# A change to a kernel

A Trainium2 kernel in raw Bass. Each change is traced through the code before it is run; then its result is given, and at the end why.

## The inputs

From the reference program:

~~~python
kernel_name = 'mk_dlrm_tower_d1_rec_r8_1bae0b'
~~~

The reference program's inputs, by name, type and shape:

~~~text
r_dense_features: float32 [512, 128]
ids: int32 [512, 26]
tbl_0: float32 [1250, 128]
tbl_1: float32 [125000, 128]
tbl_2: float32 [12500, 128]
tbl_3: float32 [1000, 128]
tbl_4: float32 [12500, 128]
tbl_5: float32 [12500, 128]
tbl_6: float32 [1000, 128]
tbl_7: float32 [1250, 128]
tbl_8: float32 [1000, 128]
tbl_9: float32 [1250, 128]
tbl_10: float32 [12500, 128]
tbl_11: float32 [1250, 128]
tbl_12: float32 [12500, 128]
tbl_13: float32 [1000, 128]
tbl_14: float32 [12500, 128]
tbl_15: float32 [12500, 128]
tbl_16: float32 [1000, 128]
tbl_17: float32 [12500, 128]
tbl_18: float32 [12500, 128]
tbl_19: float32 [1000, 128]
tbl_20: float32 [1000, 128]
tbl_21: float32 [1000, 128]
tbl_22: float32 [1000, 128]
tbl_23: float32 [1000, 128]
tbl_24: float32 [1000, 128]
tbl_25: float32 [1000, 128]
W_top1: float32 [607, 512]
b_top1: float32 [512]
W_top2: float32 [512, 256]
b_top2: float32 [256]
W_top3: float32 [256, 1]
~~~

## The kernel

This version passes the check below. Lines that stand in the diff are not repeated here, as marked.

~~~python
import numpy as np
import concourse.bass as bass
from concourse import mybir
from contextlib import ExitStack
# ... lines 5 to 16 stand in the diff
NG = len(GATHERED)
# ... lines 18 to 29 stand in the diff
ZI = 9
ZC = F // ZI
# ... lines 32 to 80 stand in the diff
        def sb(name, shape, dt=F32):
            return ctx.enter_context(nc.sbuf_tensor(name, shape, dt))
        def bank(name):
            return ctx.enter_context(nc.psum_tensor(name, [128, 512], F32))
# ... lines 85 to 95 stand in the diff
        gram_sb = sb("gram_sb", [128, F, GRP])
        zfull = sb("zfull", [128, ZROWS, GRP])
        z = sb("z", [128, ZC * ZK])
        zT = sb("zT", [ZK, ZC, 128])
        w1z_sb = sb("w1z_sb", [ZK, ZC, H1])
        w1d_sb = sb("w1d_sb", [128, 2, H1])
        w2_sb = sb("w2_sb", [128, N1, H2])
        small = sb("small", [128, N2 + N1 + N2])
        w3_sb, b1_sb, b2_sb = small[:, 0:N2], small[:, N2:N2 + N1], small[:, N2 + N1:]
        h1 = sb("h1", [128, N1, 128])
# ... lines 106 to 162 stand in the diff
            sp.dma_start(w3_sb, w3).then_inc(small_in, 16)
            sp.dma_start(b1_sb, b1).then_inc(small_in, 16)
            sp.dma_start(b2_sb, b2).then_inc(small_in, 16)
            sp.wait_ge(y_ready, TILES)
            sp.dma_start(out, y[:, :]).then_inc(y_out, 16)
            sp.wait_ge(y_out, 16)
        @block.gpsimd
        def _(pool):
            nc.gpsimd.iota(rowno[:, :], [[1, R]], base=0, channel_multiplier=R,
                           allow_small_or_imprecise_dtypes=True).then_inc(rowno_ready, 1)
            nc.gpsimd.memset(ident[:, :], 0.0).then_inc(ident_zero, 1)
            pool.wait_ge(ident_zero, 1)
            nc.gpsimd.affine_select(out=ident[:, :], in_=ident[:, :], compare_op=ALU.not_equal, fill=1.0, base=0,
                                    pattern=[[-1, 128]], channel_multiplier=1).then_inc(ident_ready, 1)
            pool.wait_ge(gids_in, 16)
            for q in range(TILES * NC_T):
                t, (lo, hi) = q // NC_T, CHUNKS[q % NC_T]
                if q >= XG_RING:
                    pool.wait_ge(flipped, FLIPS["chunk", q - XG_RING])
                for s in range(lo, hi):
                    n = t * NG + s - 1
                    pool.indirect_dma_start(xg[:, q % XG_RING, s - lo, :], None, tables[s - 1],
                                            bass.IndirectOffsetOnAxis(ap=gids[:, n:n + 1], axis=0)
# ... lines 186 to 290 stand in the diff
                    dve.wait_ge(prod_out_dve, t + 1)
# ... lines 292 to 297 stand in the diff
                elif kind == "fold":
# ... lines 299 to 338 stand in the diff
                    if FLIPS[step] > 2:
                        pe.wait_ge(flip_out, FLIPS[step] - 2)
                    for s in range(lo, hi):
                        done = nc.tensor.transpose(flip[FLIPS[step] % 2][:, 128 * (s - lo):128 * (s - lo) + 128],
# ... lines 343 to 403 stand in the diff
    i0, i1 = np.triu_indices(F, k=1)
    row = {(a, b): D + n for n, (a, b) in enumerate(zip(i0.tolist(), i1.tolist()))}
    rows = []
    for c in range(ZC):
        for k in range(NPAIR):
            for i in range(ZI):
                a, b = SLOTS[ZI * c + i], SLOTS[(ZI * c + i + 1 + k) % F]
                rows.append(row[min(a, b), max(a, b)])
    return np.array(rows)
def kernel(**inputs):
    import concourse.bacc as _bacc
# ... lines 415 to 421 stand in the diff
        one[i, :ROWS[f]] = a[f"tbl_{f}"]
    W1 = a["W_top1"]
    w1z = W1[pair_rows()]
# ... lines 425 to 431 stand in the diff
    arrays["w2"] = a["W_top2"].reshape(N1, 128, H2).transpose(1, 0, 2)
    arrays["w3"] = a["W_top3"].reshape(N2, 128).T
    arrays["b1"] = a["b_top1"].reshape(N1, 128).T
    arrays["b2"] = a["b_top2"].reshape(N2, 128).T
    arrays = {n: np.ascontiguousarray(v) for n, v in arrays.items()}
    nc = _bacc.Bacc("TRN2", target_bir_lowering=False, num_devices=1)
    ap = {n: nc.dram_tensor(n, v.shape, _mybir.dt.from_np(v.dtype), kind="ExternalInput").ap()
          for n, v in arrays.items()}
    out = nc.dram_tensor("out", (1, B), _mybir.dt.float32, kind="ExternalOutput").ap()
    build(nc, [ap[f"table_{f}"] for f in GATHERED], *(ap[n] for n in (
        "onehot_tables", "gather_ids", "onehot_ids", "dense", "w1z", "w1d", "w2", "w3", "b1", "b2")), out)
    r = _run(nc, [arrays], core_ids=[0])
    return r.results[0]["out"].reshape(B, 1)
~~~

## The check

Each version is built for the chip and then run in the instruction-level simulator with its race detector on. The run must end, and the outputs must be finite and agree with the reference within bounds. A version can fail by a data race, a semaphore race, a deadlock, NaN or inf, wrong values, a read of memory that it has not written, or a refusal by the build. The simulator fills memory that was never written with NaN and refuses most reads of bytes that still belong to an earlier tile.

## Change 1, to the kernel above

~~~diff
--- before.py
+++ after.py
@@ -5,12 +5,14 @@
 F32 = mybir.dt.float32
 F32R = mybir.dt.float32r
 I32 = mybir.dt.int32
+I16 = mybir.dt.int16
 ALU = mybir.AluOpType
 ACT = mybir.ActivationFunctionType
 B, D, NT = 512, 128, 26
 ROWS = [1250, 125000, 12500, 1000, 12500, 12500, 1000, 1250, 1000, 1250, 12500, 1250, 12500, 1000,
         12500, 12500, 1000, 12500, 12500, 1000, 1000, 1000, 1000, 1000, 1000, 1000]
-N_ONEHOT = 10
+N_ONEHOT = 12
+PAIRS = N_ONEHOT // 2
 SMALL = [f for f in range(NT) if ROWS[f] == 1000]
 ONEHOT = SMALL[len(SMALL) - N_ONEHOT:]
 GATHERED = [f for f in range(NT) if f not in ONEHOT]
@@ -18,12 +20,15 @@
 F = NT + 1
 SLOTS = [0] + [f + 1 for f in GATHERED + ONEHOT]
 TILES = B // 128
+LAST = TILES - 1
 CHUNK = 4
 CHUNKS = [(c, min(c + CHUNK, NG + 1)) for c in range(1, NG + 1, CHUNK)]
 NC_T = len(CHUNKS)
 R = 8
 GRP = 32
 HALF = GRP // 2
+PIECES = 4
+PJ = HALF // PIECES
 PAD = 5
 NPAIR = F // 2
 ZROWS = F + NPAIR
@@ -32,49 +37,85 @@
 ZK = ZI * NPAIR
 H1, H2 = 512, 256
 N1, N2 = H1 // 128, H2 // 128
-COST = {"onehot": 39, "chunk": 5, "gram": 20, "dense": 10, "fold": 5, "top1": 30, "top2": 18, "top3": 5}
-GATHER_COST, FIRST_GATHER, START = 12.5, 50, 57
+COST = {"single": 0.46, "onehot": 0.92, "chunk": 0.5, "gram": 0.5, "dense": 0.5, "fold": 0.4, "top1": 1.36,
+        "top2": 0.9, "top3": 0.5}
+START, PAIR, FIRST_GATHER, GATHER = 8.5, 7.4, 7.5, 1.3
 def schedule():
-    steps, now = [], START
-    def add(*step):
+    steps, done = [], {}
+    now = START
+    def landed(q):
+        tile, c = divmod(q, NC_T)
+        return FIRST_GATHER + GATHER * (tile * NG + CHUNKS[c][1] - 1)
+    def ready(step):
+        kind, t = step[0], step[1]
+        if kind == "chunk":
+            return landed(t)
+        if kind == "gram":
+            flips = [done["chunk", q] + 0.9 for q in range(NC_T * t, NC_T * (t + 1))]
+            free = done["gram", t - 1, step[2], PIECES - 1] + 0.8 if t else 0
+            return max(flips + [free, done["onehot", PAIRS - 1, R - 1] + 2.6])
+        if kind == "dense":
+            return done["top2", t - 1, step[2]] + 0.8 if 0 < t < LAST else done["onehot", PAIRS - 1, R - 1] + 2.6
+        if kind == "fold":
+            return done["gram", t, 1, PIECES - 1] + 3.9
+        if kind == "top1":
+            return done["fold", t] + 0.9
+        if kind == "top2":
+            return done["top1", t, 1] + 1.0
+        if kind == "top3":
+            return done["top2", t, 1] + 0.7
+    def run(step):
         nonlocal now
         steps.append(step)
         now += COST[step[0]]
-    def next_chunk():
-        return sum(s[0] == "chunk" for s in steps)
-    def gathered(q):
-        tile, c = divmod(q, NC_T)
-        return FIRST_GATHER + 22 + GATHER_COST * (tile * NG + CHUNKS[c][1] - 1)
-    def add_chunk(tile):
-        q = next_chunk()
-        if q < NC_T * min(tile + 1, TILES) and gathered(q) <= now:
-            add("chunk", q)
-    for i in range(N_ONEHOT):
-        add("onehot", i)
-        add_chunk(1)
-    for t in range(TILES):
-        rest = [(s, t - 1) for s in ("fold", "top1", "top2", "top3")] if t else []
-        while (q := next_chunk()) < NC_T * (t + 1):
-            if gathered(q) <= now or not rest:
-                now = max(now, gathered(q))
-                add("chunk", q)
-            else:
-                add(*rest.pop(0))
-        for step in rest:
-            add(*step)
-        for h in range(2):
-            add("gram", t, h)
-            add_chunk(t + 1)
-        add("dense", t)
-        add_chunk(t + 1)
-    for s in ("fold", "top1", "top2", "top3"):
-        add(s, TILES - 1)
+        done[step] = now
+    chunks = list(range(NC_T * TILES))
+    for p in range(PAIRS):
+        for step in [("single", i, j) for i in range(2) for j in range(R)] if p == 0 else [("onehot", p, j) for j in range(R)]:
+            if chunks and len(chunks) > NC_T * (TILES - 2) and landed(chunks[0]) + 0.5 <= now:
+                run(("chunk", chunks.pop(0)))
+            if p:
+                now = max(now, START + PAIR * p + 0.9 * step[2])
+            run(step)
+    mlps = [[("dense", t, 0), ("dense", t, 1), ("fold", t), ("top1", t, 0), ("top1", t, 1), ("top2", t, 0), ("top2", t, 1),
+             ("top3", t)] for t in range(TILES)]
+    order = [s[0] for s in mlps[0]]
+    grams = [("gram", t, h, k) for t in range(TILES) for h in range(2) for k in range(PIECES)]
+    def may(step):
+        kind, t = step[0], step[1]
+        if kind == "chunk":
+            return not any(g[1] < t // NC_T - 1 for g in grams)
+        if kind == "gram":
+            return (all(("chunk", q) in done for q in range(NC_T * (t + 1)))
+                    and (t < 1 or ("fold", t - 1) in done or step[2:] != (1, PIECES - 1)))
+        if kind == "dense":
+            return t == 0 or t == LAST and ("gram", t, 1, PIECES - 1) in done or ("top2", t - 1, 1) in done
+        if kind == "fold":
+            return ("gram", t, 1, PIECES - 1) in done and (t == 0 or ("top1", t - 1, 1) in done)
+        if kind == "top1":
+            return ("fold", t) in done and ("dense", t, 1) in done and (t == 0 or ("top2", t - 1, 1) in done)
+        if kind == "top2":
+            return ("top1", t, 1) in done and (t == 0 or ("top3", t - 1) in done)
+        return ("top2", t, 1) in done
+    while chunks or grams or any(mlps):
+        heads = ([("chunk", chunks[0])] if chunks else []) + grams[:1] + [m[0] for m in mlps if m]
+        heads = [s for s in heads if may(s)]
+        soon = min(max(now, ready(s)) for s in heads)
+        step = next(s for s in heads if max(now, ready(s)) <= soon)
+        now = max(now, ready(step))
+        run(step)
+        if step[0] == "chunk":
+            chunks.pop(0)
+        elif step[0] == "gram":
+            grams.pop(0)
+        else:
+            mlps[step[1]].pop(0)
     return steps
 STEPS = schedule()
 FLIPS = {step: n + 1 for n, step in enumerate(x for x in STEPS if x[0] == "chunk")}
-XG_RING = 10
-OH_RING = 16
-TAB_RING = 3
+XG_RING = 6
+OH_RING = 8
+IDS_RING = 3
 WARM_UP = 8
 def build(nc, tables, onehot_tables, gather_ids, onehot_ids, dense, w1z, w1d, w2, w3, b1, b2, out):
     with ExitStack() as ctx:
@@ -85,11 +126,11 @@
         def sem(name):
             return ctx.enter_context(nc.semaphore(name))
         xT = sb("xT", [128, TILES, 128 * F + PAD])
-        tab = sb("tab", [128, TAB_RING, R, D])
-        tab_ids = sb("tab_ids", [128, TAB_RING, B], I32)
-        th = sb("th", [128, 2, R, D], F32R)
-        tl = sb("tl", [128, 2, R, D], F32R)
-        oh = sb("oh", [128, OH_RING, B], F32R)
+        tab = sb("tab", [128, 2, 2, R, D])
+        tab_ids = sb("tab_ids", [128, IDS_RING, 2 * B], I16)
+        th = sb("th", [128, 2, 2, R, D], F32R)
+        tl = sb("tl", [128, 2, 2, R, D], F32R)
+        oh = sb("oh", [128, OH_RING, 2 * B], F32R)
         xg = sb("xg", [128, XG_RING, CHUNK, D])
         dnT = sb("dnT", [D, B])
         gids = sb("gids", [128, TILES * NG], I32)
@@ -106,57 +147,56 @@
         h2 = sb("h2", [128, N2, 128])
         ident = sb("ident", [128, 128])
         rowno = sb("rowno", [128, R])
-        rowneg = sb("rowneg", [128, 1])
         y = sb("y", [1, B])
-        acc = [bank(f"acc{i}") for i in range(2)]
+        acc = [bank(f"acc{i}") for i in range(4)]
         flip = [bank(f"flip{i}") for i in range(2)]
         prod = [bank(f"prod{i}") for i in range(2)]
-        fold, last = bank("fold"), bank("last")
+        fold, last = acc[2], acc[3]
+        def hid(t):
+            return flip if t == LAST else acc[0:2]
         gids_in, dense_in, w1_in, w2_in, small_in = map(sem, ("gids_in", "dense_in", "w1_in", "w2_in", "small_in"))
-        first_in, first_ids_in = [sem(f"first_in{i}") for i in range(2)], sem("first_ids_in")
-        tab_in = [sem(f"tab_in{i}") for i in range(TAB_RING)]
+        first_in, second_in, first_ids_in = [sem(f"first_in{i}") for i in range(2)], sem("second_in"), sem("first_ids_in")
+        tab_in = [sem(f"tab_in{i}") for i in range(2)]
+        ids_in = [sem(f"ids_in{i}") for i in range(IDS_RING)]
         xg_in = [sem(f"xg_in{i}") for i in range(XG_RING)]
         ident_zero, ident_ready, rowno_ready = sem("ident_zero"), sem("ident_ready"), sem("rowno_ready")
-        rowneg_ready = sem("rowneg_ready")
-        th_ready, tl_ready = sem("th_ready"), sem("tl_ready")
-        oh_dve, oh_act, distance = sem("oh_dve"), sem("oh_act"), sem("distance")
+        th_ready, tl_ready, oh_ready = sem("th_ready"), sem("tl_ready"), sem("oh_ready")
         oh_used, oh_out = sem("oh_used"), sem("oh_out")
         flipped, flip_out = sem("flipped"), sem("flip_out")
         prod_done, prod_out_act, prod_out_dve = sem("prod_done"), sem("prod_out_act"), sem("prod_out_dve")
-        pad_ready, turned, z_ready, folded, zT_ready = sem("pad_ready"), sem("turned"), sem("z_ready"), sem("folded"), sem("zT_ready")
+        pad_ready, turned, z_ready, folded, zT_ready = map(sem, ("pad_ready", "turned", "z_ready", "folded", "zT_ready"))
         wd_ready, dense_ready = sem("wd_ready"), sem("dense_ready")
         top1_done, h1_act, h1_dve = sem("top1_done"), sem("h1_act"), sem("h1_dve")
         top2_done, h2_act, h2_dve = sem("top2_done"), sem("h2_act"), sem("h2_dve")
         top3_done, y_ready, y_out = sem("top3_done"), sem("y_ready"), sem("y_out")
-        def tab_count(i):
-            return 32 * (i // TAB_RING + (i % TAB_RING > 0))
         def gathers_through(q):
             return sum(CHUNKS[k % NC_T][1] - CHUNKS[k % NC_T][0] for k in range(q % XG_RING, q + 1, XG_RING))
         def features(t):
             return xT[:, t, 0:128 * F].rearrange("p (b f) -> p b f", f=F)
+        def feature(slot):
+            return xT[:, :, 0:128 * F].rearrange("p t (b f) -> p t b f", f=F)[:, :, :, slot]
         def products_out(copy, h):
             return copy(gram_sb[:, :, HALF * h:HALF * h + HALF],
                         prod[h][:, 0:HALF * F].rearrange("p (j f) -> p f j", f=F))
         block = ctx.enter_context(nc.Block())
         @block.sync
         def _(sp):
-            def load_table(i):
-                if i >= TAB_RING:
-                    sp.wait_ge(tl_ready, i - TAB_RING + 4)
-                    sp.wait_ge(oh_dve, (R - 1) * (i - TAB_RING + 1))
-                    sp.wait_ge(oh_act, i - TAB_RING + 1)
-                sp.dma_start(tab_ids[:, i % TAB_RING, :],
-                             onehot_ids[i:i + 1, :].to_broadcast((128, B))).then_inc(tab_in[i % TAB_RING], 16)
-                sp.dma_start(tab[:, i % TAB_RING, :, :], onehot_tables[i]).then_inc(tab_in[i % TAB_RING], 16)
             sp.dma_start(gids[:, :], gather_ids).then_inc(gids_in, 16)
             for half in range(2):
                 rows = slice(R // 2 * half, R // 2 * (half + 1))
-                sp.dma_start(tab[:, 0, rows, :], onehot_tables[0][:, rows, :]).then_inc(first_in[half], 16)
-            load_table(1)
-            sp.dma_start(dnT[:, :], dense).then_inc(dense_in, 16)
-            load_table(2)
-            for i in range(TAB_RING, N_ONEHOT):
-                load_table(i)
+                sp.dma_start(tab[:, 0, 0, rows, :], onehot_tables[0][:, rows, :]).then_inc(first_in[half], 16)
+            sp.dma_start(tab[:, 0, 1, :, :], onehot_tables[1]).then_inc(second_in, 16)
+            for p in range(1, PAIRS):
+                if p >= IDS_RING:
+                    sp.wait_ge(oh_ready, R * (p - IDS_RING + 1))
+                sp.dma_start(tab_ids[:, p % IDS_RING, :],
+                             onehot_ids[p:p + 1, :].to_broadcast((128, 2 * B))).then_inc(ids_in[p % IDS_RING], 16)
+                if p >= 2:
+                    sp.wait_ge(tl_ready, 5 + 2 * (p - 2))
+                for i in range(2):
+                    sp.dma_start(tab[:, p % 2, i, :, :], onehot_tables[2 * p + i]).then_inc(tab_in[p % 2], 16)
+                if p == 2:
+                    sp.dma_start(dnT[:, :], dense).then_inc(dense_in, 16)
             sp.dma_start(w1d_sb[:, :, :], w1d).then_inc(w1_in, 16)
             sp.dma_start(w1z_sb[:, :, :], w1z).then_inc(w1_in, 16)
             sp.dma_start(w2_sb[:, :, :], w2).then_inc(w2_in, 16)
@@ -186,105 +226,92 @@
                                             ).then_inc(xg_in[q % XG_RING], 16)
         @block.scalar
         def _(act):
-            def table_hi(i):
-                if i:
-                    act.wait_ge(tab_in[i % TAB_RING], tab_count(i))
-                if i >= 2:
-                    act.wait_ge(oh_used, R * (i - 1))
-                for r in range(0, R, R if i else R // 4):
-                    part = slice(r, r + (R if i else R // 4))
-                    if i == 0:
-                        act.wait_ge(first_in[r // (R // 2)], 16)
-                    nc.scalar.copy(th[:, i % 2, part, :], tab[:, i % TAB_RING, part, :]).then_inc(th_ready, 1)
-            def last_onehot(i):
-                n = R * i + R - 1
-                if n >= OH_RING:
-                    act.wait_ge(oh_used, n - OH_RING + 1)
-                nc.scalar.activation(oh[:, n % OH_RING, :], tab_ids[:, i % TAB_RING, :], ACT.Abs,
-                                     bias=rowneg[:, :]).then_inc(distance, 1)
-                act.wait_ge(distance, i + 1)
-                nc.scalar.activation(oh[:, n % OH_RING, :], oh[:, n % OH_RING, :].bitcast(F32), ACT.Relu,
-                                     bias=1.0, scale=-1.0).then_inc(oh_act, 1)
-            act.dma_start(tab_ids[:, 0, :], onehot_ids[0:1, :].to_broadcast((128, B))).then_inc(first_ids_in, 16)
-            act.wait_ge(rowno_ready, 1)
-            nc.scalar.mul(rowneg[:, :], rowno[:, R - 1:R], -1.0).then_inc(rowneg_ready, 1)
-            table_hi(0)
-            act.wait_ge(rowneg_ready, 1)
-            act.wait_ge(first_ids_in, 16)
-            last_onehot(0)
+            def tables_hi(p):
+                act.wait_ge(tab_in[p % 2], 32 * ((p + 1) // 2))
+                if p >= 2:
+                    act.wait_ge(oh_used, R * (p - 1))
+                for i in range(2):
+                    nc.scalar.copy(th[:, p % 2, i, :, :], tab[:, p % 2, i, :, :]).then_inc(th_ready, 1)
+            act.dma_start(tab_ids[:, 0, :], onehot_ids[0:1, :].to_broadcast((128, 2 * B))).then_inc(first_ids_in, 16)
+            for part in range(4):
+                rows = slice(R // 4 * part, R // 4 * (part + 1))
+                act.wait_ge(first_in[part // 2], 16)
+                nc.scalar.copy(th[:, 0, 0, rows, :], tab[:, 0, 0, rows, :]).then_inc(th_ready, 1)
+            act.wait_ge(second_in, 16)
+            nc.scalar.copy(th[:, 0, 1, :, :], tab[:, 0, 1, :, :]).then_inc(th_ready, 1)
             for step in STEPS:
                 kind, t = step[0], step[1]
-                if kind == "onehot":
-                    if t + 1 < N_ONEHOT:
-                        table_hi(t + 1)
-                        last_onehot(t + 1)
-                    act.wait_ge(oh_used, R * (t + 1))
-                    nc.scalar.copy(xT[:, :, 0:128 * F].rearrange("p t (b f) -> p t b f", f=F)[:, :, :, NG + 1 + t],
-                                   acc[t % 2][:, :].rearrange("p (t b) -> p t b", b=128)).then_inc(oh_out, 1)
+                if kind in ("single", "onehot"):
+                    p, j = (0 if kind == "single" else t), step[2]
+                    if j == 0 and (kind == "onehot" or t == 1) and p + 1 < PAIRS:
+                        tables_hi(p + 1)
+                    if j == R - 1 and (kind == "onehot" or t == 1):
+                        act.wait_ge(oh_used, R * (p + 1))
+                        for i in range(2):
+                            nc.scalar.copy(feature(NG + 1 + 2 * p + i),
+                                           acc[2 * (p % 2) + i][:, :].rearrange("p (t b) -> p t b", b=128)).then_inc(oh_out, 1)
                 elif kind == "chunk":
                     tile, (lo, hi) = t // NC_T, CHUNKS[t % NC_T]
                     act.wait_ge(flipped, FLIPS[step])
                     nc.scalar.copy(features(tile)[:, :, lo:hi],
                                    flip[FLIPS[step] % 2][:, 0:128 * (hi - lo)].rearrange("p (f b) -> p b f", b=128)
                                    ).then_inc(flip_out, 1)
-                elif kind == "gram" and step[2] == 0:
+                elif kind == "gram" and step[2:] == (0, PIECES - 1):
                     act.wait_ge(prod_done, 2 * t + 1)
                     if t:
                         act.wait_ge(turned, t)
                     products_out(nc.scalar.copy, 0).then_inc(prod_out_act, 1)
-                elif kind == "top1":
+                elif kind == "top1" and step[2] == 0:
                     if t == 0:
                         act.wait_ge(small_in, 48)
                     act.wait_ge(top1_done, 2 * t + 1)
                     for n in range(2):
-                        nc.scalar.activation(h1[:, n, :], acc[0][:, 128 * n:128 * n + 128], ACT.Relu,
+                        nc.scalar.activation(h1[:, n, :], hid(t)[0][:, 128 * n:128 * n + 128], ACT.Relu,
                                              bias=b1_sb[:, n:n + 1]).then_inc(h1_act, 1)
-                elif kind == "top2":
+                elif kind == "top2" and step[2] == 0:
                     act.wait_ge(top2_done, N2 * t + 1)
-                    nc.scalar.activation(h2[:, 0, :], fold[:, 0:128], ACT.Relu, bias=b2_sb[:, 0:1]
+                    nc.scalar.activation(h2[:, 0, :], hid(t)[0][:, 0:128], ACT.Relu, bias=b2_sb[:, 0:1]
                                          ).then_inc(h2_act, 1)
                 elif kind == "top3":
                     act.wait_ge(top3_done, t + 1)
-                    nc.scalar.copy(y[:, 128 * t:128 * t + 128], last[0:1, 128:256]).then_inc(y_ready, 1)
+                    nc.scalar.copy(y[:, 128 * t:128 * t + 128], last[0:1, 0:128]).then_inc(y_ready, 1)
         @block.vector
         def _(dve):
-            def table_lo(i, part):
-                nc.vector.tensor_tensor(tl[:, i % 2, part, :], tab[:, i % TAB_RING, part, :],
-                                        th[:, i % 2, part, :].bitcast(F32), ALU.subtract).then_inc(tl_ready, 1)
-            def onehot_columns(i, j):
-                n = R * i + j
+            def table_lo(p, i, part):
+                nc.vector.tensor_tensor(tl[:, p % 2, i, part, :], tab[:, p % 2, i, part, :],
+                                        th[:, p % 2, i, part, :].bitcast(F32), ALU.subtract).then_inc(tl_ready, 1)
+            def onehot_columns(p, j):
+                n = R * p + j
                 if n >= OH_RING:
                     dve.wait_ge(oh_used, n - OH_RING + 1)
-                nc.vector.tensor_scalar(oh[:, n % OH_RING, :], tab_ids[:, i % TAB_RING, :], rowno[:, j:j + 1],
-                                        None, ALU.is_equal).then_inc(oh_dve, 1)
-            def build_onehot(i):
-                dve.wait_ge(th_ready, i + 4)
-                if i >= 2:
-                    dve.wait_ge(oh_used, R * (i - 1))
-                table_lo(i, slice(0, R))
-                for j in range(R - 1):
-                    onehot_columns(i, j)
+                nc.vector.tensor_scalar(oh[:, n % OH_RING, :], tab_ids[:, p % IDS_RING, :], rowno[:, j:j + 1],
+                                        None, ALU.is_equal).then_inc(oh_ready, 1)
             nc.vector.memset(xT[:, :, 128 * F:], 0.0).then_inc(pad_ready, 1)
             dve.wait_ge(rowno_ready, 1)
             dve.wait_ge(first_ids_in, 16)
             for part in range(4):
-                for j in range(R // 4 * part, min(R // 4 * (part + 1), R - 1)):
+                for j in range(R // 4 * part, R // 4 * (part + 1)):
                     onehot_columns(0, j)
                 dve.wait_ge(th_ready, part + 1)
-                table_lo(0, slice(R // 4 * part, R // 4 * (part + 1)))
+                table_lo(0, 0, slice(R // 4 * part, R // 4 * (part + 1)))
+            dve.wait_ge(th_ready, 5)
+            table_lo(0, 1, slice(0, R))
+            for p in range(1, PAIRS):
+                if p >= 2:
+                    dve.wait_ge(oh_used, R * (p - 1))
+                for i in range(2):
+                    dve.wait_ge(th_ready, 5 + 2 * (p - 1) + i + 1)
+                    table_lo(p, i, slice(0, R))
+                dve.wait_ge(ids_in[p % IDS_RING], 16 * (p // IDS_RING + (p % IDS_RING > 0)))
+                for j in range(R):
+                    onehot_columns(p, j)
+            dve.wait_ge(dense_in, 16)
+            nc.vector.tensor_copy(feature(0), dnT[:, :].rearrange("p (t b) -> p t b", b=128)).then_inc(dense_ready, 1)
+            dve.wait_ge(w1_in, 32)
+            nc.vector.tensor_tensor(w1d_sb[:, 0, :], w1d_sb[:, 0, :], w1d_sb[:, 1, :], ALU.add).then_inc(wd_ready, 1)
             for step in STEPS:
                 kind, t = step[0], step[1]
-                if kind == "onehot":
-                    if t + 1 < N_ONEHOT:
-                        build_onehot(t + 1)
-                    else:
-                        dve.wait_ge(dense_in, 16)
-                        nc.vector.tensor_copy(xT[:, :, 0:128 * F].rearrange("p t (b f) -> p t b f", f=F)[:, :, :, 0],
-                                              dnT[:, :].rearrange("p (t b) -> p t b", b=128)).then_inc(dense_ready, 1)
-                        dve.wait_ge(w1_in, 32)
-                        nc.vector.tensor_tensor(w1d_sb[:, 0, :], w1d_sb[:, 0, :], w1d_sb[:, 1, :], ALU.add
-                                                ).then_inc(wd_ready, 1)
-                elif kind == "gram" and step[2] == 1:
+                if kind == "gram" and step[2:] == (1, PIECES - 1):
                     dve.wait_ge(prod_done, 2 * t + 2)
                     products_out(nc.vector.tensor_copy, 1).then_inc(prod_out_dve, 1)
                     dve.wait_ge(prod_out_act, t + 1)
@@ -292,6 +319,8 @@
                     nc.vector.transpose(zfull[:, 0:F, :], gram_sb[:, :, :])
                     nc.vector.transpose(zfull[:, F:ZROWS, :], gram_sb[:, 0:NPAIR, :]).then_inc(turned, 1)
                     dve.wait_ge(turned, t + 1)
+                    if t:
+                        dve.wait_ge(folded, t)
                     pairs = bass.AP(zfull, GRP, [[ZROWS * GRP, 128], [(GRP + 1) * ZI, ZC], [GRP, NPAIR], [GRP + 1, ZI]])
                     nc.vector.tensor_copy(z[:, :].rearrange("p (c k i) -> p c k i", c=ZC, i=ZI), pairs
                                           ).then_inc(z_ready, 1)
@@ -299,40 +328,47 @@
                     dve.wait_ge(folded, t + 1)
                     nc.vector.tensor_copy(zT[:, :, :].rearrange("p c b -> p (c b)"), fold[0:ZK, 0:128 * ZC]
                                           ).then_inc(zT_ready, 1)
-                elif kind == "top1":
+                elif kind == "top1" and step[2] == 1:
                     if t == 0:
                         dve.wait_ge(small_in, 48)
                     dve.wait_ge(top1_done, 2 * t + 2)
                     for n in range(2, N1):
-                        nc.vector.tensor_scalar(h1[:, n, :], acc[1][:, 128 * (n - 2):128 * (n - 1)], b1_sb[:, n:n + 1], 0.0,
-                                                ALU.add, ALU.max).then_inc(h1_dve, 1)
-                elif kind == "top2":
+                        nc.vector.tensor_scalar(h1[:, n, :], hid(t)[1][:, 128 * (n - 2):128 * (n - 1)], b1_sb[:, n:n + 1],
+                                                0.0, ALU.add, ALU.max).then_inc(h1_dve, 1)
+                elif kind == "top2" and step[2] == 1:
                     dve.wait_ge(top2_done, N2 * t + 2)
-                    nc.vector.tensor_scalar(h2[:, 1, :], last[:, 0:128], b2_sb[:, 1:2], 0.0,
+                    nc.vector.tensor_scalar(h2[:, 1, :], hid(t)[1][:, 0:128], b2_sb[:, 1:2], 0.0,
                                             ALU.add, ALU.max).then_inc(h2_dve, 1)
         @block.tensor
         def _(pe):
+            def onehot_matmuls(p, i, j):
+                n = R * p + j
+                out_i = acc[2 * (p % 2) + i][:, :]
+                one = oh[:, n % OH_RING, B * i:B * i + B]
+                nc.tensor.matmul(out_i, th[:, p % 2, i, j, :], one, start=(j == 0), stop=False)
+                return nc.tensor.matmul(out_i, tl[:, p % 2, i, j, :], one, start=False, stop=(j == R - 1))
             pe.wait_ge(ident_ready, 1)
             for _ in range(WARM_UP):
                 nc.tensor.matmul(prod[0][:, 0:128], ident[:, :], ident[:, :], start=True, stop=True)
             for step in STEPS:
                 kind, t = step[0], step[1]
-                if kind == "onehot":
-                    if t:
-                        pe.wait_ge(tl_ready, t + 4)
-                    if t >= 2:
-                        pe.wait_ge(oh_out, t - 1)
-                    for j in range(R):
-                        n = R * t + j
-                        if t == 0:
-                            pe.wait_ge(tl_ready, j // (R // 4) + 1)
-                        if j < R - 1:
-                            pe.wait_ge(oh_dve, (R - 1) * t + j + 1)
-                        else:
-                            pe.wait_ge(oh_act, t + 1)
-                        nc.tensor.matmul(acc[t % 2][:, :], th[:, t % 2, j, :], oh[:, n % OH_RING, :], start=(j == 0), stop=False)
-                        nc.tensor.matmul(acc[t % 2][:, :], tl[:, t % 2, j, :], oh[:, n % OH_RING, :], start=False,
-                                         stop=(j == R - 1)).then_inc(oh_used, 1)
+                if kind == "single":
+                    j = step[2]
+                    pe.wait_ge(tl_ready, 5 if t else j // (R // 4) + 1)
+                    if t == 0:
+                        pe.wait_ge(oh_ready, j + 1)
+                    done = onehot_matmuls(0, t, j)
+                    if t == 1:
+                        done.then_inc(oh_used, 1)
+                elif kind == "onehot":
+                    j = step[2]
+                    if j == 0:
+                        pe.wait_ge(tl_ready, 5 + 2 * t)
+                        if t >= 2:
+                            pe.wait_ge(oh_out, 2 * (t - 1))
+                    pe.wait_ge(oh_ready, R * t + j + 1)
+                    onehot_matmuls(t, 0, j)
+                    onehot_matmuls(t, 1, j).then_inc(oh_used, 1)
                 elif kind == "chunk":
                     tile, (lo, hi) = t // NC_T, CHUNKS[t % NC_T]
                     pe.wait_ge(xg_in[t % XG_RING], 16 * gathers_through(t))
@@ -343,61 +379,74 @@
                                                    xg[:, t % XG_RING, s - lo, :], ident[:, :])
                     done.then_inc(flipped, 1)
                 elif kind == "gram":
-                    h = step[2]
-                    if h == 0:
+                    h, k = step[2:]
+                    if h == 0 and k == 0:
                         pe.wait_ge(flip_out, FLIPS["chunk", NC_T * (t + 1) - 1])
-                        pe.wait_ge(oh_out, N_ONEHOT)
-                        pe.wait_ge(dense_ready, 1)
-                        pe.wait_ge(pad_ready, 1)
-                    if t:
+                        if t == 0:
+                            pe.wait_ge(oh_out, N_ONEHOT)
+                            pe.wait_ge(dense_ready, 1)
+                            pe.wait_ge(pad_ready, 1)
+                    if t and k == 0:
                         pe.wait_ge(prod_out_dve if h else prod_out_act, t)
-                    for j in range(HALF):
+                    for j in range(PJ * k, PJ * k + PJ):
                         for s in range(4):
                             f0 = F * (GRP * s + HALF * h + j)
                             done = nc.tensor.matmul(prod[h][GRP * s:GRP * s + GRP, F * j:F * j + F],
                                                     xT[:, t, f0:f0 + GRP], xT[:, t, f0:f0 + F], start=True, stop=True)
-                    done.then_inc(prod_done, 1)
+                    if k == PIECES - 1:
+                        done.then_inc(prod_done, 1)
                 elif kind == "dense":
-                    if t == 0:
+                    i = step[2]
+                    if t == 0:
+                        pe.wait_ge(oh_out, N_ONEHOT)
                         pe.wait_ge(w1_in, 32)
                         pe.wait_ge(wd_ready, 1)
-                    for n in range(N1):
-                        nc.tensor.matmul(acc[n // 2][:, 128 * (n % 2):128 * (n % 2) + 128], w1d_sb[:, 0, 128 * n:128 * n + 128],
-                                         dnT[:, 128 * t:128 * t + 128], start=(n % 2 == 0), stop=False,
-                                         skip_group_check=True)
+                    elif t == LAST:
+                        pe.wait_ge(flip_out, len(FLIPS))
+                    else:
+                        pe.wait_ge(h2_dve if i else h2_act, t)
+                    for n in range(2):
+                        nc.tensor.matmul(hid(t)[i][:, 128 * n:128 * n + 128],
+                                         w1d_sb[:, 0, 128 * (2 * i + n):128 * (2 * i + n) + 128],
+                                         dnT[:, 128 * t:128 * t + 128], start=(n == 0), stop=False, skip_group_check=True)
                 elif kind == "fold":
+                    if t == 0:
+                        pe.wait_ge(oh_out, N_ONEHOT)
+                    else:
+                        pe.wait_ge(zT_ready, t)
                     pe.wait_ge(z_ready, t + 1)
                     for c in range(ZC):
-                        done = nc.tensor.transpose(fold[0:ZK, 128 * c:128 * c + 128], z[:, ZK * c:ZK * c + ZK],
-                                                   ident[:, :])
+                        done = nc.tensor.transpose(fold[0:ZK, 128 * c:128 * c + 128], z[:, ZK * c:ZK * c + ZK], ident[:, :])
                     done.then_inc(folded, 1)
                 elif kind == "top1":
-                    pe.wait_ge(zT_ready, t + 1)
+                    i = step[2]
+                    if i == 0:
+                        pe.wait_ge(zT_ready, t + 1)
+                    for n in range(2):
+                        for c in range(ZC):
+                            done = nc.tensor.matmul(hid(t)[i][:, 128 * n:128 * n + 128],
+                                                    w1z_sb[:, c, 128 * (2 * i + n):128 * (2 * i + n) + 128], zT[:, c, :],
+                                                    start=False, stop=(c == ZC - 1), skip_group_check=True)
+                    done.then_inc(top1_done, 1)
+                elif kind == "top2":
+                    m = step[2]
+                    if t == 0:
+                        pe.wait_ge(w2_in, 16)
                     for n in range(N1):
-                        for c in range(ZC):
-                            done = nc.tensor.matmul(acc[n // 2][:, 128 * (n % 2):128 * (n % 2) + 128],
-                                                    w1z_sb[:, c, 128 * n:128 * n + 128], zT[:, c, :],
-                                                    start=False, stop=(c == ZC - 1), skip_group_check=True)
-                        if n % 2:
-                            done.then_inc(top1_done, 1)
-                elif kind == "top2":
-                    if t == 0:
-                        pe.wait_ge(w2_in, 16)
+                        if m == 0 and n % 2 == 0:
+                            pe.wait_ge(h1_dve if n else h1_act, 2 * t + 2)
+                        done = nc.tensor.matmul(hid(t)[m][:, 0:128], w2_sb[:, n, 128 * m:128 * m + 128],
+                                                h1[:, n, :], start=(n == 0), stop=(n == N1 - 1))
+                    done.then_inc(top2_done, 1)
+                elif kind == "top3":
+                    if t == 0:
+                        pe.wait_ge(small_in, 48)
                     else:
                         pe.wait_ge(y_ready, t)
-                    for m, out_m in enumerate((fold[:, 0:128], last[:, 0:128])):
-                        for n in range(N1):
-                            pe.wait_ge(h1_dve if n >= 2 else h1_act, 2 * t + n % 2 + 1)
-                            done = nc.tensor.matmul(out_m, w2_sb[:, n, 128 * m:128 * m + 128],
-                                                    h1[:, n, :], start=(n == 0), stop=(n == N1 - 1))
-                        done.then_inc(top2_done, 1)
-                elif kind == "top3":
-                    if t == 0:
-                        pe.wait_ge(small_in, 48)
+                    pe.wait_ge(h2_act, t + 1)
+                    pe.wait_ge(h2_dve, t + 1)
                     for m in range(N2):
-                        pe.wait_ge(h2_act if m == 0 else h2_dve, t + 1)
-                    for m in range(N2):
-                        done = nc.tensor.matmul(last[0:1, 128:256], w3_sb[:, m:m + 1], h2[:, m, :],
+                        done = nc.tensor.matmul(last[0:1, 0:128], w3_sb[:, m:m + 1], h2[:, m, :],
                                                 start=(m == 0), stop=(m == N2 - 1))
                     done.then_inc(top3_done, 1)
 def pair_rows():
@@ -415,7 +464,7 @@
     from concourse import mybir as _mybir
     from concourse.bass_utils import run_bass_kernel_spmd as _run
     a = {n: np.asarray(v) for n, v in inputs.items()}
-    ids = a["ids"].reshape(TILES, 128, NT)
+    ids = np.ascontiguousarray(a["ids"]).reshape(TILES, 128, NT)
     dense = a["r_dense_features"].T
     one = np.zeros((N_ONEHOT, 128 * R, D), np.float32)
     for i, f in enumerate(ONEHOT):
@@ -425,7 +474,7 @@
     arrays = {f"table_{f}": a[f"tbl_{f}"] for f in GATHERED}
     arrays["onehot_tables"] = one.reshape(N_ONEHOT, 128, R, D)
     arrays["gather_ids"] = ids[:, :, GATHERED].transpose(1, 0, 2).reshape(128, TILES * NG)
-    arrays["onehot_ids"] = ids[:, :, ONEHOT].transpose(2, 0, 1).reshape(N_ONEHOT, B)
+    arrays["onehot_ids"] = ids.view(np.int16).reshape(B, NT, 2)[:, ONEHOT, 0].T.reshape(PAIRS, 2 * B)
     arrays["dense"] = dense
     arrays["w1z"] = w1z.reshape(ZC, ZK, H1).transpose(1, 0, 2)
     arrays["w1d"] = np.stack([W1[:D], W1[-D:]], axis=1)
~~~

### Trace

1. Hunks, in order.
- Constants: `N_ONEHOT` 10→12, `PAIRS` 6, `LAST`, `PIECES`, `I16`.
- `schedule()` is rewritten: `STEPS` has "single", "onehot" (p, j), "chunk", "gram" (t, h, k), "dense"/"top1"/"top2" (t, i), "fold", "top3".
- Rings: `XG_RING` 6, `OH_RING` 8, `IDS_RING` 3; `tab`, `th`, `tl`, `oh`, `tab_ids` are shaped for pairs.
- PSUM: four `acc` banks; `fold`=acc[2], `last`=acc[3]; `hid(t)` is acc[0:2], or `flip` for the last tile.
- Semaphores: `second_in`, `ids_in`, `oh_ready` new; `oh_dve`, `oh_act`, `distance`, `rowneg_ready` gone.
- SP, ACT, DVE and PE streams are rewritten; host ids become int16 pairs.

2. Shapes and space. Twelve features have 1000 rows (3, 6, 8, 13, 16, 19–25), so NG=14, F=27, and CHUNKS is (1,5),(5,9),(9,13),(13,15), with NC_T=4 and 16 chunks. PSUM: acc 4 + flip 2 + prod 2 = 8 banks, exactly the supply. SBUF: tab +4 KiB, th and tl +8 KiB each, xg −8 KiB, the other rings equal. The sum is near 189,500 bytes against about 208 KiB usable. It fits.

3. Host ids. `gids` is I32 and loads the same array, so a row viewed as int16 has two halves and index 0 is the low one. Ids stay below 1000. `.T.reshape(PAIRS, 2 * B)` places feature 2p at columns 0–511 and 2p+1 at 512–1023, matching `oh[:, n % OH_RING, B * i:B * i + B]`. `rowno[p,j]` is 8p+j, matching the `[128, R, D]` table layout. `is_equal` on DVE reads int16 and an fp32 pointer scalar and writes fp32r in SBUF; the Trainium skill's VectorE page says stream elements convert to fp32, exact at this size. Legal and right.

4. Table loads. Does `tab_in` count correctly? Pair 0 uses `first_in` and `second_in`. Pairs 1..5 use slots 1,0,1,0,1, so `32 * ((p + 1) // 2)` gives 32, 32, 64, 64, 96, each the full total. SP reuses a slot after `tl_ready >= 5 + 2 * (p - 2)`: pair 0 makes 4+1, later pairs 2 each, so that is the last subtract of pair p−2. The subtract itself waited on `th_ready`, so ACT's read is finished too. For ids, p=1,2,3,4,5 wait 16,16,16,32,32. Slot 0 is refilled after `oh_ready >= 8`, when pair 0's columns are built. Each refill starts only after the prior count was consumed, so no increments mix.

5. One-hot ring. DVE n=8 (p=1, j=0) needs `oh_used >= 1`. That comes from `single(1,0)`, whose matmuls follow `single(0,0)` on PE; matmuls complete in order by the Trainium skill's TensorE page, so both readers of slot 0 are done. Middle: n=27 needs oh_used 20. Last: n=47 needs 40, the last step of pair 4. PE for (5,7) needs `oh_ready` 48. Consistent.

6. th/tl reuse and prologue cycles. `tables_hi(p+1)` runs at ACT step (p,0) and waits oh_used 8p, so pair p−1 is done with that slot. DVE repeats the wait for `tl`. PE pair p waits `tl_ready` 5+2p, whose th came at ACT step (p−1,0). Suspicion: DVE builds all pairs before its STEPS; can PE or ACT need a DVE step first? Up to the last onehot they use only gathers, flips and prologue products. Afterwards DVE waits `dense_in` (issued at p=2) and `w1_in`, which SP reaches once tl_ready is 11. No cycle.

7. acc reuse in one-hot. Pair p uses acc[2*(p%2)+i]; PE waits `oh_out >= 2 * (t - 1)`, two copies per pair through t−2. Pair 5 waits 8. Good. Features land at slots 15..26, matching SLOTS.

8. Schedule legality: `t == 0 or t == LAST and (...) or ("top2", t - 1, 1) in done`. The last disjunct also admits dense(3) once top2(2,1) is done, perhaps before the last chunk. PE would then wait `flip_out >= 16` ahead of the chunk that supplies it: deadlock? The order has to be run.
Eight chunks run within the one-hot phase, which ends at 8.5 + 6·7.36 + 8·0.5 ≈ 56.7. Tile-0 grams start at 59.3 and end at 63.3; chunks 8–11 end at 65.3; gram(1,·) through (1,1,2) ends at 68.8; dense(0) at 69.8; fold(0) at 70.2; gram(1,1,3) at 70.7. Chunk 12 runs to 71.2. Grams of tile 2 with chunk 13 then run to 75.2, top1(0) to 77.9, chunk 14 to 78.4, top2(0) to 80.7, and chunk 15 (landed 80.3) to 81.2. At that point only top2(0) is finished, far from top2(2,1). All chunks precede dense(3). It closes.

9. Does `min` ever see no heads, or `ready` miss a key? gram(1,1,3) needs fold(0), which needs dense(0) and gram(0,1,3); gram(2,1,3) needs fold(1), which becomes head after dense(1), after top2(0,1). The oldest MLP can always advance. Each `done[...]` in `ready` is implied by `may` or by list order.

10. Gathers. With ring 6, q=6 waits FLIPS[0]=1 and q=15 waits FLIPS[9]=10, flips PE performs in order. `gathers_through` sums the slot's chunks, so each wait is for the full total. Fine.

11. gram. k=0 of h=0 waits `flip_out` 4(t+1), and for t=0 also oh_out 12, dense_ready, pad_ready. Later tiles inherit those by PE order. Bank reuse: `prod_out_dve if h else prod_out_act` ≥ t. The last stationary read ends at 27·127+32=3461=3456+5, inside the zeroed pad. The increment is on k=3 only; prod_done is 2t+1, then 2t+2, as readers expect.

12. z chain. ACT waits `turned >= t` before overwriting gram_sb. DVE's new `dve.wait_ge(folded, t)` guards z; `may` puts fold(t−1) before gram(t,1,3), so no cycle. fold waits `zT_ready >= t` for its bank. DVE's zT write waits folded t+1, and PE issues fold(t) after top1(t−1,1), so those reads are complete.

13. hid banks, the riskiest sharing. dense(0) waits oh_out 12. dense(1), dense(2) wait h2_act or h2_dve ≥ t, so top2's result in that bank has been read. dense(3) waits all 16 flip copies. Within a tile, dense n=0 starts and clears the bank's bits, and n=1 overwrites clear bits; top1 then adds. top2 overwrites the same bank: m=0, n=0 waits h1_act 2t+2 (both ACT reads), n=2 waits h1_dve 2t+2 (both DVE reads), and m=1 follows. So no PE write meets a reader in its bank.

14. h1, h2, last. top1(t) follows top2(t−1,1), protecting h1; top2(t) follows top3(t−1), protecting h2. top3 waits h2 counts t+1 and y_ready t, protecting acc[3]; at t=0 its one-hot copies were covered by dense(0)'s wait. dnT is covered through wd_ready, w1z by w1_in 32, w2 by w2_in, biases by small_in 48.

15. ACT and DVE follow the same STEPS; each wait in them names an earlier or the same PE step, so no cross-engine cycle remains. Step 8's loose condition is harmless for the computed order. The riskiest access is top2 overwriting `hid(t)`, closed by `pe.wait_ge(h1_dve if n else h1_act, 2 * t + 2)`. Nothing traced fails, so the forecast is a pass.

Verdict before the run: it passes the check (chance of passing: 84 in 100).

### Result

The version passed the check. It also gave the right result on a Trainium2 chip.

## Why change 1 passed

A near version failed with a data race:

~~~text
PsumBankConflict: PSUM bank conflict (core 0): PE WRITE(acc0) and the earlier Activation READ(acc0) both use PSUM bank 0, partitions 0-31, and nothing orders them: the earlier instruction is Activation instruction #47 and engine PE is only synchronized with Activation instructions through #46.
Prior Instruction I-364 : ACT Activation out=[dt.float32@h1_set+128:[[512, 128], [1, 128]]] in=[dt.float32@acc0_set+128:[[512, 128], [1, 128]], dt.float32@small_set+3:[[8, 128], [1, 1]], 1, 0] func=ActivationFunctionType.Relu  update:S[h1_act]++1
[cut]
~~~

From that version to this one:

~~~diff
--- before.py
+++ after.py
@@ -434,6 +434,6 @@
                         pe.wait_ge(w2_in, 16)
                     for n in range(N1):
-                        if m == 0:
-                            pe.wait_ge(h1_dve if n >= 2 else h1_act, 2 * t + n % 2 + 1)
+                        if m == 0 and n % 2 == 0:
+                            pe.wait_ge(h1_dve if n else h1_act, 2 * t + 2)
                         done = nc.tensor.matmul(hid(t)[m][:, 0:128], w2_sb[:, n, 128 * m:128 * m + 128],
                                                 h1[:, n, :], start=(n == 0), stop=(n == N1 - 1))
~~~

The easiest place to break is `top2`. This change moves its output from the separate `fold` and `last` banks, which protected the earlier kernel, into `hid(t)`, the banks that `top1` has just filled and from which ACT and DVE still read.

ACT makes two reads of `hid(t)[0]`, one per 128 columns, each raising `h1_act` by 1. The first matmul of m=0 overwrites columns 0:128 of that bank. It is kept safe by `pe.wait_ge(h1_dve if n else h1_act, 2 * t + 2)`, which at n=0 waits for both reads.

The near version waited `2 * t + n % 2 + 1`, so only 2t+1 at n=0: the first read. The message fits this: the unordered instruction I-364 reads `acc0_set+128` into `h1_set+128`, the second block, and PE is synchronized through #46 while that read is #47. The columns differ but the bank does not. The deciding rule, in the message and the Trainium skill's PSUM page, is that two engines may not use one bank and quadrant at once.

`hid(t)[1]` was safe in both versions: m=0 reaches an `h1_dve` count of 2t+2 by n=3 at the latest, before m=1 writes it.

The trace in hindsight. The forecast was right. Step 13 decided it: it names `hid(t)` as the riskiest sharing and closes it with the wait for "both ACT reads".

Step 15 is false in "each wait in them names an earlier or the same PE step". `dve.wait_ge(prod_out_act, t + 1)` names an ACT count, `act.wait_ge(turned, t)` a DVE count, and others name DMAs. Its conclusion stands: those ACT and DVE producers sit at earlier steps.

The other recounted numbers hold: 189,548 bytes of SBUF, eight PSUM banks, `tl_ready` 11, and chunk 15 at about 81.2 with only top2(0) finished. The run confirms that step 8's loose `dense` condition deadlocked nothing.

To carry over. When a matmul output moves into a PSUM bank that another engine reads in several instructions, check that the first overwrite waits for the last of those reads, since disjoint columns of one bank and quadrant still conflict.
